# A change to a kernel

A Trainium2 kernel in raw Bass. Each change is traced through the code before it is run; then its result is given, and at the end why.

## The inputs

The reference program's inputs, by name, type and shape:

~~~text
L0_attn_x: float32 [8, 512, 256]
L0_attn_ln_w: float32 [256]
L0_attn_ln_b: float32 [256]
L0_attn_Wq: float32 [256, 256]
L0_attn_Wk: float32 [256, 256]
L0_attn_Wv: float32 [256, 512]
L0_attn_Wg: float32 [256, 512]
L0_attn_g_norm_w: float32 [128]
L0_attn_Wo: float32 [512, 256]
L0_ffn_wqkv: float32 [2, 256, 1536]
L0_ffn_q_scale: float32 [2, 64]
L0_ffn_k_scale: float32 [2, 64]
L0_ffn_wo: float32 [2, 512, 256]
L0_ffn_ln_g: float32 [2, 256]
L0_ffn_ln_b: float32 [2, 256]
L0_ffn_w1: float32 [2, 256, 1364]
L0_ffn_b1: float32 [2, 1364]
L0_ffn_w2: float32 [2, 682, 256]
L0_ffn_b2: float32 [2, 256]
L1_attn_W_DQ: float32 [256, 64]
L1_attn_W_UQ: float32 [64, 256]
L1_attn_W_QR: float32 [64, 128]
L1_attn_W_DKV: float32 [256, 64]
L1_attn_W_UK: float32 [64, 256]
L1_attn_W_UV: float32 [64, 256]
L1_attn_W_KR: float32 [256, 8]
L1_attn_W_O: float32 [256, 256]
L1_ffn_gate_w: float32 [256, 8]
L1_ffn_w1: float32 [8, 256, 1024]
L1_ffn_w2: float32 [8, 1024, 256]
~~~

## The kernel

This version passes the check below. Parts that the changes do not touch are left out, as marked.

~~~python
import concourse.bass as bass
from concourse import mybir
from contextlib import ExitStack
# ... lines 4 to 9 stand in the diff
P = 128
B, T, D = 8, 512, 256
NT = T // P
DC = D // P
# ... lines 14 to 16 left out
DEPTH, HEADS, DH, WINDOW = 2, 8, 64, 128
INNER = HEADS * DH
HID = 682
HCH = 120
NHC = 6
HSZ = [min(HCH, HID - HCH * c) for c in range(NHC)]
LH, LDH, LDR, LAT = 16, 16, 8, 64
LG = 4
# ... lines 25 to 30 stand in the diff
    else:
        j = [("curT", t) for t in range(NT)]
    j += [("v", t) for t in range(NT)]
    for t in range(NT):
# ... lines 35 to 38 left out
    j += [("S", u) for u in range(2 * NT)]
# ... lines 40 to 50 left out
def dve_jobs(l):
# ... lines 52 to 64 left out
    j += [("w2", t) for t in range(NT)]
    if l == 0:
        j += [("rout", t) for t in range(NT)]
    else:
        j += [("lat",), ("kr",)] + [("kc", g) for g in range(LG)] + [("lq", g) for g in range(LG)]
        for h in range(LH):
# ... lines 71 to 96 stand in the diff
    with ctx:
        def sb(name, shape, dt=F32):
            return ctx.enter_context(nc.sbuf_tensor(f"L{l}_{name}", shape, dt))
        def sem(name):
            return ctx.enter_context(nc.semaphore(f"L{l}_{name}"))
        W = {}
        first = (("rWqk", [P, DC, 512]), ("rWv", [P, DC, RV]), ("rWg", [P, DC, RV]), ("rWo", [P, RH, D]),
                 ("rln", [P, 2, DC]), ("rgn", [P, 1]), ("rC", [P, NT, 8, 32]), ("rS", [P, NT, 8, 2, 32]))
# ... lines 105 to 111 left out
        for n, shape in (second if l else first) + both + layer:
# ... lines 113 to 116 left out
        ident = sb("ident", [P, P])
# ... lines 118 to 121 left out
        x_tm = sb("x_tm", [P, NT, D])
        xn = sb("xn", [P, NT, D])
        cur = sb("cur", [P, NT, D])
        curT = sb("curT", [P, DC, T + 1])
# ... lines 126 to 132 left out
        s_tm = sb("s_tm", [P, NT, D])
        ARENA = 20480 + 2048
        arena = sb("arena", [P, ARENA])
        at = [0]
# ... lines 137 to 159 left out
        hT = qkT.rearrange("p c n -> p (c n)")[:, 0:NHC * T].rearrange("p (c n) -> p c n", c=NHC)
        gl = v_tm.rearrange("p t n -> p (t n)")[:, 0:2 * T].rearrange("p (b n) -> p b n", b=2)
        at[0] = 0
# ... lines 163 to 166 left out
        rm1 = view(2 * T).rearrange("p (b n) -> p b n", b=2)
        rm2 = view(2 * T).rearrange("p (b n) -> p b n", b=2)
        latT = view(2 * T).rearrange("p (b n) -> p b n", b=2)
        aT = view(LG * T).rearrange("p (g n) -> p g n", g=LG)
# ... lines 171 to 176 stand in the diff
        ssq = sb("ssq", [P, NT, 16])
        rinv = sb("rinv", [P, NT, 16])
        mx = sb("mx", [P, 2 * NT, 4])
        rsum = sb("rsum", [P, 2 * NT, 4])
# ... lines 181 to 183 left out
        rd = sb("rd", [P, NT, LH])
        rt = sb("rt", [P, 8, NT, E])
        rt1 = sb("rt1", [P, 8, NT])
        pA = [ctx.enter_context(nc.psum_tensor(f"L{l}_pA{i}", [P, 1024], F32)) for i in range(2)]
        pD = [ctx.enter_context(nc.psum_tensor(f"L{l}_pD{i}", [P, 1024], F32)) for i in range(2)]
        loaded = sem("loaded")
        const_p = sem("const_p")
        const_v = sem("const_v")
        per_batch = []
        def bsem(name):
            s = sem(name)
            per_batch.append(s)
            return s
        x_in = bsem("x_in")
        mmA = bsem("mmA")
        outA = bsem("outA")
        mmD = bsem("mmD")
        outD = bsem("outD")
        v_step = bsem("v_step")
# ... lines 203 to 205 left out
        rstd = bsem("rstd")
# ... lines 207 to 218 left out
        shifted = [bsem(f"shifted{t}") for t in range(NT)]
        fin_silu = bsem("fin_silu")
        x1_rdy = bsem("x1_rdy")
        stores = bsem("stores")
# ... lines 223 to 229 stand in the diff
        block = ctx.enter_context(nc.Block())
        names = list(W)
        @block.sync
        def _(sp):
# ... lines 234 to 244 stand in the diff
                    if t == 0:
                        sp.dma_start(hB[0:1, 0, :], I["zrow"]).then_inc(shifted[t], 16)
                    else:
# ... lines 248 to 273 stand in the diff
            def slotA(name):
                k = AJ[name]
                assert k == na[0], (name, k, na[0])
                na[0] += 1
                if k >= 2:
                    pe.wait_ge(outA, k - 1)
                return pA[k % 2]
            def slotD(name):
                k = DJ[name]
                assert k == nd[0], (name, k, nd[0])
                nd[0] += 1
                if k >= 2:
                    pe.wait_ge(outD, k - 1)
                return pD[k % 2]
# ... lines 288 to 300 left out
            def latent_attention():
# ... lines 302 to 304 left out
                xT = lambda c: curT[:, c, 1:T + 1]
# ... lines 306 to 326 left out
                def values(g):
                    pe.wait_ge(masked, 4 * g + 4)
                    pe.wait_ge(outA, AJ["lv", NT - 1] + 1)
                    ps = slotA(("av", g))
                    for kt, off in ((0, 0), (1, 512), (2, 1024), (3, 896)):
                        for i in range(4):
                            last = nc.tensor.matmul(ps[32 * i:32 * i + 32, kt * P:T], Vaug[:, kt, 4 * g + i, :],
                                                    Pl[:, g % 2, i, off:off + T - kt * P], start=(kt == 0), stop=(kt == NT - 1))
                    last.then_inc(mmA, 1)
                for g in range(LG):
                    pe.wait_ge(lq_rdy, g + 1)
                    pe.wait_ge(outD, DJ["kc", g] + 1)
                    for i in range(4):
# ... lines 340 to 345 left out
                        score(ps[:, 896:1024], 3).then_inc(mmD, 1)
                        ps = slotD(("s2", 4 * g + i))
                        score(ps[:, 0:256], 2).then_inc(mmD, 1)
# ... lines 349 to 351 left out
                pe.wait_ge(outA, AJ["av", LG - 1] + 1)
                for t in range(NT):
# ... lines 354 to 356 left out
                    last.then_inc(mmD, 1)
                for t in range(NT):
                    pe.wait_ge(outD, DJ["aTM", t] + 1)
                    transposes(("attnT", t), lambda c: attn[:, t, c * P:(c + 1) * P], DC)
                for t in range(NT):
                    pe.wait_ge(outA, AJ["attnT", t] + 1)
                    ps = slotD(("lo", t))
                    project(ps[:, 0:D], lambda c: attnT[:, c, tile_cols(t)], lambda c: W["lWo"][:, c, :], DC).then_inc(mmD, 1)
# ... lines 365 to 370 stand in the diff
            with pe.Fori(0, B):
                for t in range(NT if l else 0):
                    if t == 0:
                        pe.wait_ge(x_in, 48)
                    transposes(("curT", t), lambda c: cur[:, t, c * P:(c + 1) * P], DC)
                for t in range(0 if l else NT):
                    pe.wait_ge(norm, t + 1)
                    transposes(("xT", t), lambda c: xn[:, t, c * P:(c + 1) * P], DC)
# ... lines 379 to 381 left out
                for t in range(NT):
                    pe.wait_ge(outA, AJ["curT" if l else "xT", t] + 1)
                    ps = slotD(("qk", t))
                    project(ps[:, 0:512], shifted_lhs(t), lambda c: W["wqkv"][:, c, 0:512], DC)
                    project(ps[:, 512:1024], shifted_lhs(t), lambda c: W["wqkv"][:, c, 512:1024], DC).then_inc(mmD, 1)
                    ps = slotA(("v", t))
                    project(ps[:, 0:512], shifted_lhs(t), lambda c: W["wqkv"][:, c, 1024:1536], DC).then_inc(mmA, 1)
                for t in range(NT):
                    if l == 0:
                        zl = lambda c: zT[:, c, tile_cols(t)]
                        pe.wait_ge(outA, AJ["zaT", t] + 1)
                        ps = slotD(("rqk", t))
                        project(ps[:, 0:512], zl, lambda c: W["rWqk"][:, c, :], DC).then_inc(mmD, 1)
# ... lines 395 to 490 left out
                for t in range(NT):
# ... lines 492 to 494 left out
                    rows = [min(HCH, HSZ[c] + (c == NHC - 1)) for c in range(NHC)]
                    project(ps[:, 0:D], lambda c: hT[0:rows[c], c, tile_cols(t)], lambda c: W["w2"][0:rows[c], c, :], NHC).then_inc(mmD, 1)
# ... lines 497 to 507 left out
        def _(act):
            na = [0]
            def take(name):
                k = AJ[name]
                assert k == na[0], (name, k, na[0])
                na[0] += 1
                act.wait_ge(mmA, k + 1)
                return pA[k % 2]
# ... lines 516 to 524 left out
            def latent_attention():
# ... lines 526 to 536 left out
                for g in range(LG):
                    for i in range(4):
                        act.wait_ge(outD, DJ["s2", 4 * g + i] + 1)
                        ph = Pl[:, g % 2, i, :]
# ... lines 541 to 552 left out
            with act.Fori(0, B):
# ... lines 554 to 607 left out
                act.sem_inc(arrive, 1)
                act.wait_ge(go["act"], 1)
                act.sem_clear(go["act"])
        @block.gpsimd
        def _(pool):
            n = [0]
            def step(ins):
                n[0] += 1
                ins.then_inc(p_const, 1)
                pool.wait_ge(p_const, n[0])
            step(nc.gpsimd.memset(ident[:], 0.0))
            step(nc.gpsimd.affine_select(out=ident[:], in_=ident[:], compare_op=ALU.not_equal, fill=1.0, base=0,
                                         pattern=[[-1, P]], channel_multiplier=1))
            step(nc.gpsimd.tensor_copy(identb[:], ident[:]))
            step(nc.gpsimd.memset(tri[:], 1.0))
            step(nc.gpsimd.affine_select(out=tri[:], in_=tri[:], compare_op=ALU.is_ge, fill=0.0, base=0,
                                         pattern=[[1, P]], channel_multiplier=-1))
            step(nc.gpsimd.memset(maskw[:], 0.0))
            step(nc.gpsimd.affine_select(out=maskw[:, 0, :], in_=maskw[:, 0, :], compare_op=ALU.is_ge, fill=-1e30, base=0,
                                         pattern=[[1, P]], channel_multiplier=-1))
            step(nc.gpsimd.affine_select(out=maskw[:, 1, :], in_=maskw[:, 1, :], compare_op=ALU.is_ge, fill=-1e30, base=0,
                                         pattern=[[-1, P]], channel_multiplier=1))
            step(nc.gpsimd.memset(half[:], -0.5))
# ... lines 631 to 636 stand in the diff
            def rsqrt_tile(k):
                pool.wait_ge(var_rdy, k + 1)
                t = k % NT
                nc.gpsimd.tensor_tensor(rs[:, t:t + 1], ve[:, t:t + 1], half[:, 0:1], ALU.pow).then_inc(rstd, 1)
            with pool.Fori(0, B):
                for k in range(0 if l else 2 * NT):
                    rsqrt_tile(k)
                for t in range(NT):
                    pool.wait_ge(ssq_rdy, t + 1)
                    nc.gpsimd.tensor_tensor(rinv[:, t, :], ssq[:, t, :], half[:], ALU.pow)
                    nc.gpsimd.tensor_tensor(qk[:, t, :], qk[:, t, :], rot[:, t % 2, :], ALU.add).then_inc(rinv_rdy, 1)
                if l == 0:
                    for t in range(NT):
                        pool.wait_ge(outD, DJ["rqk", t] + 1)
                        nc.gpsimd.tensor_tensor(rqk[:, t, :], rqk[:, t, :], rot[:, t % 2, 0:512], ALU.add).then_inc(rqk_rdy, 1)
# ... lines 652 to 656 left out
                if l:
                    for t in range(NT):
                        rsqrt_tile(NT + t)
                    for g in range(LG):
                        pool.wait_ge(outD, DJ["lq", g] + 1)
                        nc.gpsimd.tensor_tensor(QT[:, g, :], rm1[:, g % 2, :], rm2[:, g % 2, :], ALU.add).then_inc(lq_rdy, 1)
                    for h in range(LH):
                        pool.wait_ge(lexp, h + 1)
                        ph = Pl[:, (h // 4) % 2, h % 4, :]
                        nc.gpsimd.tensor_tensor(ph[:, 0:P], ph[:, 0:P], tri[:], ALU.mult)
# ... lines 667 to 673 stand in the diff
        @block.vector
        def _(dve):
            nd, ns, nln = [0], [0], [0]
            def take(name):
                k = DJ[name]
                assert k == nd[0], (name, k, nd[0])
                nd[0] += 1
                dve.wait_ge(mmD, k + 1)
                return pD[k % 2]
            def step(ins):
                ns[0] += 1
                ins.then_inc(v_step, 1)
                dve.wait_ge(v_step, ns[0])
# ... lines 687 to 690 left out
            def ln_stats(t, parts):
# ... lines 692 to 695 left out
                nc.vector.tensor_scalar(ve[:, t:t + 1], mv[:, t, 1:2], EPS, None, ALU.add).then_inc(var_rdy, 1)
# ... lines 697 to 703 left out
            def latent_attention():
# ... lines 705 to 722 left out
                for g in range(LG):
# ... lines 724 to 727 left out
                    nc.vector.tensor_tensor(rm2[:, g % 2, :], ps[:, T:2 * T], W["lsin"][:], ALU.mult).then_inc(outD, 1)
                for h in range(LH):
                    g = h // 4
                    if g >= 2 and h % 4 == 0:
                        dve.wait_ge(mmA, AJ["av", g - 2] + 1)
                    ph = Pl[:, g % 2, h % 4, :]
                    ps = take(("s1", h))
                    nc.vector.tensor_scalar(ph[:, 0:1024], ps[:], 80.0, -80.0, ALU.min, ALU.max).then_inc(outD, 1)
                    ps = take(("s2", h))
                    nc.vector.tensor_scalar(ph[:, 1024:1280], ps[:, 0:256], 80.0, -80.0, ALU.min, ALU.max).then_inc(outD, 1)
                for t in range(NT):
# ... lines 739 to 741 left out
                    nc.vector.tensor_tensor(heads(attn[:, t, :], LH), pv[:, :, 0:LDH], per_head(rd[:, t, :], LDH), ALU.mult).then_inc(outD, 1)
                for t in range(NT):
                    ps = take(("lo", t))
                    nc.vector.tensor_copy(s2[:, t, :], ps[:, 0:D]).then_inc(outD, 1)
                ps = take(("rt",))
                lg = ps[:, 0:NT * E].rearrange("p (t e) -> p t e", t=NT)
                wide = lambda ap: ap.unsqueeze(2).broadcast_to((P, NT, E))
                step(nc.vector.tensor_reduce(rt1[:, 0], lg, AX.X, ALU.max))
                nc.vector.tensor_tensor(rt[:, 0], lg, wide(rt1[:, 0]), ALU.subtract).then_inc(outD, 1)
                dve.wait_ge(a_step, 1)
# ... lines 752 to 773 stand in the diff
                nc.vector.tensor_tensor(Ct[:, t], W["fC"][:, t], W["qks"][:, 0], ALU.mult)
                last = nc.vector.tensor_tensor(St[:, t], W["fS"][:, t], W["qks"][:, 1], ALU.mult)
            if l == 0:
                last = nc.vector.tensor_scalar(W["rWo"][:], W["rWo"][:], W["rgn"][:, 0:1], None, ALU.mult)
            last.then_inc(const_v, 1)
            dve.wait_ge(const_v, 1)
            with dve.Fori(0, B):
                dve.wait_ge(x_in, 48 if l else 16)
# ... lines 782 to 791 left out
                def scale_qk(t):
                    dve.wait_ge(rinv_rdy, t + 1)
                    nc.vector.tensor_tensor(heads(qk[:, t, :], 16), heads(qk[:, t, :], 16), per_head(rinv[:, t, :], DH), ALU.mult).then_inc(qk_rdy, 1)
# ... lines 795 to 829 left out
                        nc.vector.tensor_reduce(mx[:, u, :], heads(pA[AJ["S", u] % 2][:], 4)[:, :, lo:256], AX.X, ALU.max, negate=True).then_inc(mx_rdy, 1)
# ... lines 831 to 848 left out
                if l == 0:
                    def gate(t):
# ... lines 851 to 878 left out
                for t in range(NT):
                    ps = take(("wo", t))
                    nc.vector.tensor_tensor(cur[:, t, :], ps[:, 0:D], stream[:, t, :], ALU.add).then_inc(outD, 1)
# ... lines 882 to 887 left out
                for c in range(NHC):
                    n = HSZ[c]
                    ps = take(("a", c))
                    dve.wait_ge(outA, AJ["g", c] + 1)
                    nc.vector.scalar_tensor_tensor(out=hT[0:n, c, :], in0=ps[0:n, 0:T], scalar=W["b1"][0:n, 0, c:c + 1], in1=gl[0:n, c % 2, :],
                                                   op0=ALU.add, op1=ALU.mult).then_inc(outD, 1)
                for t in range(NT):
                    ps = take(("w2", t))
                    nc.vector.tensor_tensor(cur[:, t, :], ps[:, 0:D], cur[:, t, :], ALU.add).then_inc(outD, 1)
                if l == 0:
                    for t in range(NT):
                        ps = take(("rout", t))
                        nc.vector.tensor_tensor(s_tm[:, t, :], ps[:, 0:D], xn[:, t, :], ALU.add).then_inc(outD, 1)
                if l:
                    latent_attention()
# ... lines 903 to 985 stand in the diff
                            pe.wait_ge(trc, w)
                        for c in range(FC):
                            last = nc.tensor.transpose(pt[:, c * P:(c + 1) * P], h[:, w % 2, c * P:(c + 1) * P], ident[:])
                        last.then_inc(tr, 1)
# ... lines 990 to 1077 stand in the diff
    ang = (np.arange(T, dtype=f)[:, None] * inv.astype(f)).astype(np.float64)
    gamma = 1.0 - 2.0 ** (-5.0 - np.arange(RH))
    rC = np.zeros((T, 8, 32))
    rS = np.zeros((T, 8, 2, 32))
# ... lines 1082 to 1090 left out
    base = (hi.astype(np.float64) + 0.4 * DH) / (1.4 * DH)
# ... lines 1092 to 1111 left out
def arrange(a):
# ... lines 1113 to 1126 left out
    w2 = np.zeros((HCH, DEPTH, NHC, D), np.float32)
# ... lines 1128 to 1161 left out
def kernel(**inputs):
# ... lines 1163 to 1169 left out
    ins = {k: nc.dram_tensor(f"in_{k}", v.shape, _mybir.dt.from_np(v.dtype), kind="ExternalInput").ap() for k, v in arrays.items()}
# ... lines 1171 to 1174 left out
~~~

## The check

Each version is built for the chip and then run in the instruction-level simulator with its race detector on. The run must end, and the outputs must be finite and agree with the reference within bounds. A version can fail by a data race, a semaphore race, a deadlock, NaN or inf, wrong values, a read of memory that it has not written, or a refusal by the build. The simulator fills memory that was never written with NaN and refuses most reads of bytes that still belong to an earlier tile. The race detector takes semaphore waits and drains, with what follows from them, as order. Queue order serves between TensorE's matmuls and transposes, except in the row-tile case below; on another engine it does not order a compute instruction's write after an earlier compute instruction's read, whatever the distance. It also counts as data races, when nothing orders them, two engines on one PSUM bank and 32-partition quadrant, reads included; two matmuls from different row tiles of one tiling mode into one bank and quadrant; and two Pool instructions in which different Q7 cores both read or both write the same 16 partitions, the cores being counted from each operand's start partition. A wait on an engine's compute instruction covers its earlier compute instructions. Most reads of SBUF or PSUM bytes last written under another tensor's name are refused, padding included.

## Change 1, to the kernel above

~~~diff
--- before.py
+++ after.py
@@ -4,6 +4,7 @@
 import numpy as np
 F32 = mybir.dt.float32
 BF16 = mybir.dt.bfloat16
+I32 = mybir.dt.int32
 ALU = mybir.AluOpType
 ACT = mybir.ActivationFunctionType
 AX = mybir.AxisListType
@@ -25,6 +26,11 @@
 SQ24 = float(np.sqrt(np.float32(LDH + LDR)))
 E, F = 8, 1024
 FC = F // P
+TOPK = 2
+REG = B * T + P
+NTILES = (B * T * TOPK + E * (P - 1)) // P + 1
+UNROLL = 12
+assert NTILES % UNROLL == 0
 def act_jobs(l):
     if l == 0:
         j = [("xT", t) for t in range(NT)] + [("zaT", t) for t in range(NT)]
@@ -71,26 +77,30 @@
             j += [("s1", h), ("s2", h)]
         j += [("aTM", t) for t in range(NT)]
         j += [("lo", t) for t in range(NT)]
-        j += [("rt",)]
+        j += [("rt",), ("rank",)]
     return j
 def place(h):
     return 2 * (h % 2) + h // 2
 def build(nc, I, O):
     x_d = I["x"].rearrange("b (t p) c -> b p t c", p=P)
     out_d = O.rearrange("b (t p) c -> (b t) p c", p=P)
-    scratch = lambda n, s: nc.dram_tensor(n, s, F32, kind="Internal").ap()
-    x1_s = scratch("x1_s", [B, P, NT, D])
-    s2_s = scratch("s2_s", [B, P, NT, D])
-    cw_s = scratch("cw_s", [B, P, NT, E])
-    x1T_s = scratch("x1T_s", [B, P, NT, DC, P])
-    moe_s = scratch("moe_s", [B * NT, P, D])
-    cur_s = scratch("cur_s", [B, P, NT, D])
-    s_s = scratch("s_s", [B, P, NT, D])
-    block_layer(nc, I, 0, x_d, cur_s, s_s, x1_s, s2_s, cw_s, x1T_s)
-    block_layer(nc, I, 1, x_d, cur_s, s_s, x1_s, s2_s, cw_s, x1T_s)
-    block_moe(nc, I, x1T_s, cw_s, moe_s)
-    block_out(nc, x1_s, s2_s, moe_s, out_d)
-def block_layer(nc, I, l, x_d, cur_s, s_s, x1_s, s2_s, cw_s, x1T_s):
+    scratch = lambda n, s, dt=F32: nc.dram_tensor(n, s, dt, kind="Internal").ap()
+    S = {
+        "cur": scratch("cur_s", [B, P, NT, D]),
+        "s": scratch("s_s", [B, P, NT, D]),
+        "x1": scratch("x1_s", [B, P, NT, D]),
+        "s2": scratch("s2_s", [B, P, NT, D]),
+        "route": scratch("route_s", [B, P, 4, NT]),
+        "count": scratch("count_s", [P, E]),
+        "rows": scratch("rows_s", [E * REG + P, D]),
+        "tile": scratch("tile_s", [P, 3, E]),
+        "y": scratch("y_s", [NTILES * P, D]),
+    }
+    block_layer(nc, I, 0, x_d, S)
+    block_layer(nc, I, 1, x_d, S)
+    block_moe(nc, I, S)
+    block_out(nc, S, out_d)
+def block_layer(nc, I, l, x_d, S):
     AJ = {n: i for i, n in enumerate(act_jobs(l))}
     DJ = {n: i for i, n in enumerate(dve_jobs(l))}
     ctx = ExitStack()
@@ -171,6 +181,15 @@
         if l:
             Vaug = sb("Vaug", [P, NT, LH, 32])
             iota8 = sb("iota8", [P, NT, E])
+            region = sb("region", [P, NT, E])
+            before = sb("before", [P, P])
+            ones = sb("ones", [P, P])
+            zrows = sb("zrows", [P, D])
+            counts = sb("counts", [P, NT + 1, E])
+            counts_i = sb("counts_i", [P, E], I32)
+            route = sb("route", [P, 4, NT])
+            rows_i = sb("rows_i", [P, 2 * NT], I32)
+            zero_in = sem("zero_in")
         attn = z
         attnT = zT
         s2 = s_tm
@@ -223,7 +242,9 @@
         lq_rdy = bsem("lq_rdy")
         lexp = bsem("lexp")
         masked = bsem("masked")
-        cw_rdy = bsem("cw_rdy")
+        chosen = bsem("chosen")
+        rows_rdy = bsem("rows_rdy")
+        scattered = bsem("scattered")
         arrive = bsem("arrive")
         p_const = sem("p_const")
         go = {e: sem("go_" + e) for e in ("pe", "act", "dve", "pool")}
@@ -234,11 +255,13 @@
             for n in names:
                 sp.dma_start(W[n][:], source[n]).then_inc(loaded, 16)
             sp.wait_ge(const_v, 1)
+            if l:
+                sp.dma_start(S["rows"][E * REG:E * REG + P, :], zrows[:]).then_inc(zero_in, 16)
             with sp.Fori(0, B) as b:
                 sp.dma_start(x_tm[:], x_d[b]).then_inc(x_in, 16)
                 if l:
-                    sp.dma_start(cur[:], cur_s[b]).then_inc(x_in, 16)
-                    sp.dma_start(s_tm[:], s_s[b]).then_inc(x_in, 16)
+                    sp.dma_start(cur[:], S["cur"][b]).then_inc(x_in, 16)
+                    sp.dma_start(s_tm[:], S["s"][b]).then_inc(x_in, 16)
                 for t in range(NT):
                     sp.wait_ge(outD, DJ["wo", t] + 1)
                     sp.dma_start(hB[1:P, t, :], cur[0:P - 1, t, P:D]).then_inc(shifted[t], 16)
@@ -248,26 +271,29 @@
                         sp.dma_start(hB[0:1, t, :], cur[P - 1:P, t - 1, P:D]).then_inc(shifted[t], 16)
                 if l == 0:
                     sp.wait_ge(outD, DJ["w2", NT - 1] + 1)
-                    sp.dma_start(cur_s[b], cur[:]).then_inc(stores, 16)
+                    sp.dma_start(S["cur"][b], cur[:]).then_inc(stores, 16)
                     sp.wait_ge(outD, DJ["rout", NT - 1] + 1)
-                    sp.dma_start(s_s[b], s_tm[:]).then_inc(stores, 16)
+                    sp.dma_start(S["s"][b], s_tm[:]).then_inc(stores, 16)
                     sp.wait_ge(stores, 32)
                 else:
                     sp.wait_ge(x1_rdy, NT)
-                    sp.dma_start(x1_s[b], x_tm[:]).then_inc(stores, 16)
-                    for t in range(NT):
-                        sp.wait_ge(outA, AJ["x1T", t] + 1)
-                        sp.dma_start(x1T_s[b][:, t], curT[:, :, 1 + P * t:1 + P * (t + 1)]).then_inc(stores, 16)
+                    sp.dma_start(S["x1"][b], x_tm[:]).then_inc(stores, 16)
                     sp.wait_ge(outD, DJ["lo", NT - 1] + 1)
-                    sp.dma_start(s2_s[b], s2[:]).then_inc(stores, 16)
-                    sp.wait_ge(cw_rdy, 1)
-                    sp.dma_start(cw_s[b], rt[:, 7]).then_inc(stores, 16)
-                    sp.wait_ge(stores, 16 * (3 + NT))
+                    sp.dma_start(S["s2"][b], s2[:]).then_inc(stores, 16)
+                    sp.wait_ge(outD, DJ["rank",] + 1)
+                    sp.dma_start(S["route"][b], route[:]).then_inc(stores, 16)
+                    sp.wait_ge(stores, 16 * 3)
                 sp.wait_ge(arrive, 4)
                 for s in per_batch:
                     sp.sem_clear(s)
                 for g in go.values():
                     sp.sem_inc(g, 1)
+            if l:
+                sp.dma_start(S["count"], counts[:, 0, :]).then_inc(zero_in, 16)
+                for e in range(E):
+                    end = sp.value_load(counts_i[0:1, e:e + 1], min_val=0, max_val=B * T)
+                    sp.dma_start(S["rows"][bass.ds(end + e * REG, P), :], zrows[:]).then_inc(zero_in, 16)
+                sp.wait_ge(zero_in, 16 * (E + 2))
         @block.tensor
         def _(pe):
             na, nd = [0], [0]
@@ -365,6 +391,11 @@
                 ps = slotD(("rt",))
                 for t in range(NT):
                     last = project(ps[:, t * E:(t + 1) * E], lambda c: curT[:, c, 1 + t * P:1 + (t + 1) * P], lambda c: W["gw"][:, c, :], DC)
+                last.then_inc(mmD, 1)
+                pe.wait_ge(chosen, 1)
+                ps = slotD(("rank",))
+                for i, m in enumerate((before, ones)):
+                    last = nc.tensor.matmul(ps[:, i * NT * E:(i + 1) * NT * E], m[:], rt[:, 3].rearrange("p t e -> p (t e)"), start=True, stop=True)
                 last.then_inc(mmD, 1)
             pe.wait_ge(loaded, 16 * len(names))
             pe.wait_ge(const_v, 1)
@@ -631,6 +662,12 @@
             if l:
                 for e in range(E):
                     step(nc.gpsimd.memset(iota8[:, :, e:e + 1], float(E - e)))
+                    step(nc.gpsimd.memset(region[:, :, e:e + 1], float(e * REG)))
+                step(nc.gpsimd.memset(ones[:], 1.0))
+                step(nc.gpsimd.memset(zrows[:], 0.0))
+                step(nc.gpsimd.memset(counts[:], 0.0))
+                step(nc.gpsimd.affine_select(out=before[:], in_=ones[:], compare_op=ALU.is_ge, fill=0.0, base=-1,
+                                             pattern=[[1, P]], channel_multiplier=-1))
                 step(nc.gpsimd.memset(Vaug[:], 0.0))
                 step(nc.gpsimd.memset(Vaug[:, :, :, LDH:LDH + 1], 1.0))
             nc.gpsimd.memset(curT[:, :, 0:1], 0.0).then_inc(const_p, 1)
@@ -667,7 +704,16 @@
                         nc.gpsimd.tensor_tensor(ph[:, 512:640], ph[:, 512:640], tri[:], ALU.mult)
                         pair = ph[:, 896:1152].rearrange("p (a n) -> p a n", a=2)
                         nc.gpsimd.tensor_tensor(pair, pair, tri[:].unsqueeze(1).broadcast_to((P, 2, P)), ALU.mult).then_inc(masked, 1)
-                pool.wait_ge(masked, LH) if l else pool.wait_ge(rstd, 3 * NT)
+                if l:
+                    pool.wait_ge(rows_rdy, 1)
+                    for k in range(TOPK):
+                        for t in range(NT):
+                            nc.gpsimd.indirect_dma_start(out=S["rows"], out_offset=bass.IndirectOffsetOnAxis(ap=rows_i[:, k * NT + t:k * NT + t + 1], axis=0),
+                                                         in_=xn[:, t, :], in_offset=None).then_inc(scattered, 16)
+                    pool.wait_ge(scattered, 16 * TOPK * NT)
+                    pool.wait_ge(masked, LH)
+                else:
+                    pool.wait_ge(rstd, 3 * NT)
                 pool.sem_inc(arrive, 1)
                 pool.wait_ge(go["pool"], 1)
                 pool.sem_clear(go["pool"])
@@ -752,22 +798,33 @@
                 step(nc.vector.tensor_reduce(rt1[:, 1], rt[:, 1], AX.X, ALU.add))
                 step(nc.vector.reciprocal(rt1[:, 2], rt1[:, 1]))
                 step(nc.vector.tensor_tensor(rt[:, 2], rt[:, 1], wide(rt1[:, 2]), ALU.mult))
-                for k in range(2):
-                    step(nc.vector.tensor_reduce(rt1[:, 3], rt[:, 2], AX.X, ALU.max))
-                    step(nc.vector.tensor_tensor(rt[:, 3], rt[:, 2], wide(rt1[:, 3]), ALU.is_equal))
+                for k in range(TOPK):
+                    best = rt1[:, 3 + k]
+                    step(nc.vector.tensor_reduce(best, rt[:, 2], AX.X, ALU.max))
+                    step(nc.vector.tensor_tensor(rt[:, 3], rt[:, 2], wide(best), ALU.is_equal))
                     step(nc.vector.tensor_tensor(rt[:, 4], rt[:, 3], iota8[:], ALU.mult))
-                    step(nc.vector.tensor_reduce(rt1[:, 4], rt[:, 4], AX.X, ALU.max))
-                    step(nc.vector.tensor_tensor(rt[:, 5 + k], iota8[:], wide(rt1[:, 4]), ALU.is_equal))
+                    step(nc.vector.tensor_reduce(rt1[:, 5], rt[:, 4], AX.X, ALU.max))
+                    step(nc.vector.tensor_tensor(rt[:, 5 + k], iota8[:], wide(rt1[:, 5]), ALU.is_equal))
                     if k == 0:
-                        step(nc.vector.tensor_tensor(rt[:, 7], rt[:, 5], wide(rt1[:, 3]), ALU.mult))
-                        step(nc.vector.tensor_copy(rt1[:, 5], rt1[:, 3]))
                         step(nc.vector.scalar_tensor_tensor(out=rt[:, 2], in0=rt[:, 5], scalar=-4.0, in1=rt[:, 2], op0=ALU.mult, op1=ALU.add))
-                step(nc.vector.tensor_tensor(rt[:, 6], rt[:, 6], wide(rt1[:, 3]), ALU.mult))
-                step(nc.vector.tensor_tensor(rt[:, 7], rt[:, 7], rt[:, 6], ALU.add))
-                step(nc.vector.tensor_tensor(rt1[:, 6], rt1[:, 5], rt1[:, 3], ALU.add))
+                nc.vector.tensor_tensor(rt[:, 3], rt[:, 5], rt[:, 6], ALU.add).then_inc(chosen, 1)
+                step(nc.vector.tensor_tensor(rt1[:, 6], rt1[:, 3], rt1[:, 4], ALU.add))
                 step(nc.vector.reciprocal(rt1[:, 7], rt1[:, 6]))
-                nc.vector.tensor_tensor(rt[:, 7], rt[:, 7], wide(rt1[:, 7]), ALU.mult).then_inc(cw_rdy, 1)
-                dve.wait_ge(cw_rdy, 1)
+                step(nc.vector.tensor_tensor(route[:, 2:4, :], rt1[:, 3:5], rt1[:, 7:8].broadcast_to((P, 2, NT)), ALU.mult))
+                ps = take(("rank",))
+                rank = ps[:, 0:NT * E].rearrange("p (t e) -> p t e", t=NT)
+                total = ps[:, NT * E:2 * NT * E].rearrange("p (t e) -> p t e", t=NT)
+                for t in range(NT):
+                    step(nc.vector.tensor_tensor(counts[:, t + 1], total[:, t], counts[:, t], ALU.add))
+                step(nc.vector.tensor_tensor(rt[:, 1], rank, counts[:, 0:NT], ALU.add))
+                step(nc.vector.tensor_tensor(rt[:, 2], rt[:, 1], region[:], ALU.add))
+                for k in range(TOPK):
+                    step(nc.vector.tensor_tensor(rt[:, 4], rt[:, 2], rt[:, 5 + k], ALU.mult))
+                    step(nc.vector.tensor_reduce(route[:, k, :], rt[:, 4], AX.X, ALU.add))
+                nc.vector.tensor_copy(rows_i[:], route[:, 0:2, :].rearrange("p k t -> p (k t)")).then_inc(rows_rdy, 1)
+                step(nc.vector.tensor_copy(counts[:, 0], counts[:, NT]))
+                nc.vector.tensor_copy(counts_i[:], counts[:, 0]).then_inc(outD, 1)
+                dve.wait_ge(outD, DJ["rank",] + 1)
             dve.wait_ge(loaded, 16 * len(names))
             dve.wait_ge(const_p, 1)
             for t in range(NT):
@@ -903,83 +960,130 @@
                 dve.sem_inc(arrive, 1)
                 dve.wait_ge(go["dve"], 1)
                 dve.sem_clear(go["dve"])
-def block_moe(nc, I, x1T_s, cw_s, moe_s):
+def block_moe(nc, I, S):
     ctx = ExitStack()
     with ctx:
         def sb(name, shape, dt=F32):
-            return ctx.enter_context(nc.sbuf_tensor(name, shape, dt))
+            return ctx.enter_context(nc.sbuf_tensor("m_" + name, shape, dt))
         def sem(name):
-            return ctx.enter_context(nc.semaphore(name))
-        w1 = sb("m_w1", [P, E, DC, F])
-        w2 = sb("m_w2", [P, E, FC, D])
-        ident = sb("m_ident", [P, P])
-        xT = sb("m_xT", [P, DC, P])
-        cw = sb("m_cw", [P, E])
-        h = sb("m_h", [P, 2, F])
-        hT = sb("m_hT", [P, 2, F])
-        acc = sb("m_acc", [P, 2, D])
-        ph = [ctx.enter_context(nc.psum_tensor(f"mh{i}", [P, F], F32)) for i in range(2)]
-        pt = ctx.enter_context(nc.psum_tensor("mt", [P, F], F32))
-        py = [ctx.enter_context(nc.psum_tensor(f"my{i}", [P, 512], F32)) for i in range(2)]
-        wl = sem("m_wl")
-        idr = sem("m_idr")
-        zero = sem("m_zero")
-        per_tile = []
+            return ctx.enter_context(nc.semaphore("m_" + name))
+        w1 = sb("w1", [P, E, DC, F])
+        w2 = sb("w2", [P, E, FC, D])
+        ident = sb("ident", [P, P])
+        xin = sb("xin", [P, UNROLL, D])
+        xT = sb("xT", [P, 2, DC, P])
+        h = sb("h", [P, 2, F])
+        hT = sb("hT", [P, 2, F])
+        y = sb("y", [P, 2, D])
+        cnt = sb("cnt", [P, E])
+        k128 = sb("k128", [P, B * T // P])
+        full = sb("full", [P, E, B * T // P])
+        tl = sb("tl", [P, E])
+        end = sb("end", [P, E + 1])
+        jot = sb("jot", [P, NTILES])
+        past = sb("past", [P, NTILES, E])
+        tmp = sb("tmp", [P, NTILES, E])
+        ex = sb("ex", [P, NTILES])
+        start = sb("start", [P, NTILES])
+        row = sb("row", [P, 2, NTILES])
+        ex_i = sb("ex_i", [P, NTILES], I32)
+        row_i = sb("row_i", [P, NTILES], I32)
+        shift = sb("shift", [P, 3, E])
+        ph = [ctx.enter_context(nc.psum_tensor(f"m_ph{i}", [P, F], F32)) for i in range(2)]
+        pt = ctx.enter_context(nc.psum_tensor("m_pt", [P, F], F32))
+        px = ctx.enter_context(nc.psum_tensor("m_px", [P, 512], F32))
+        py = ctx.enter_context(nc.psum_tensor("m_py", [P, 512], F32))
+        wl = sem("wl")
+        cl = sem("cl")
+        const = sem("const")
+        p_const = sem("p_const")
+        v_step = sem("v_step")
+        table = sem("table")
+        t_out = sem("t_out")
+        per_loop = []
         def bsem(name):
             s = sem(name)
-            per_tile.append(s)
+            per_loop.append(s)
             return s
-        xin = bsem("m_xin")
-        up = bsem("m_up")
-        gel = bsem("m_gel")
-        tr = bsem("m_tr")
-        trc = bsem("m_trc")
-        dn = bsem("m_dn")
-        ac = bsem("m_ac")
-        st = bsem("m_st")
-        arrive = bsem("m_arrive")
-        go = {e: sem("m_go_" + e) for e in ("pe", "act", "dve")}
+        xl = [bsem(f"xl{u}") for u in range(UNROLL)]
+        xt = bsem("xt")
+        xtc = bsem("xtc")
+        up = bsem("up")
+        gel = bsem("gel")
+        tr = bsem("tr")
+        trc = bsem("trc")
+        dn = bsem("dn")
+        yc = bsem("yc")
+        st = bsem("st")
+        arrive = bsem("arrive")
+        go = {e: sem("go_" + e) for e in ("pe", "act", "dve")}
         block = ctx.enter_context(nc.Block())
-        NTILES = B * NT
+        NK = B * T // P
         @block.gpsimd
         def _(pool):
-            nc.gpsimd.memset(ident[:], 0.0).then_inc(zero, 1)
-            pool.wait_ge(zero, 1)
-            nc.gpsimd.affine_select(out=ident[:], in_=ident[:], compare_op=ALU.not_equal, fill=1.0, base=0,
-                                    pattern=[[-1, P]], channel_multiplier=1).then_inc(idr, 1)
+            n = [0]
+            def step(ins):
+                n[0] += 1
+                ins.then_inc(p_const, 1)
+                pool.wait_ge(p_const, n[0])
+            step(nc.gpsimd.memset(ident[:], 0.0))
+            step(nc.gpsimd.affine_select(out=ident[:], in_=ident[:], compare_op=ALU.not_equal, fill=1.0, base=0,
+                                         pattern=[[-1, P]], channel_multiplier=1))
+            step(nc.gpsimd.iota(k128[:], [[P, NK]], base=0, channel_multiplier=0, allow_small_or_imprecise_dtypes=True))
+            step(nc.gpsimd.iota(shift[:, 1], [[REG, E]], base=0, channel_multiplier=0, allow_small_or_imprecise_dtypes=True))
+            nc.gpsimd.iota(jot[:], [[1, NTILES]], base=0, channel_multiplier=0, allow_small_or_imprecise_dtypes=True).then_inc(const, 1)
         @block.sync
         def _(sp):
+            sp.dma_start(cnt[:], S["count"]).then_inc(cl, 16)
             for e in range(E):
                 sp.dma_start(w1[:, e], I["m_w1"][e]).then_inc(wl, 16)
                 sp.dma_start(w2[:, e], I["m_w2"][e]).then_inc(wl, 16)
-            with sp.Fori(0, B) as b:
-                for t in range(NT):
-                    sp.dma_start(xT[:], x1T_s[b][:, t]).then_inc(xin, 16)
-                    sp.dma_start(cw[:], cw_s[b][:, t]).then_inc(xin, 16)
-                    sp.wait_ge(ac, E)
-                    sp.dma_start(moe_s[b * NT + t], acc[:, (E - 1) % 2, :]).then_inc(st, 16)
-                    sp.wait_ge(st, 16)
-                    sp.wait_ge(arrive, 3)
-                    for s in per_tile:
-                        sp.sem_clear(s)
-                    for g in go.values():
-                        sp.sem_inc(g, 1)
+            sp.wait_ge(table, 1)
+            sp.dma_start(S["tile"], shift[:]).then_inc(t_out, 16)
+            with sp.Fori(0, NTILES // UNROLL) as it:
+                for u in range(UNROLL):
+                    r = sp.value_load(row_i[0:1, bass.ds(it * UNROLL + u, 1)], min_val=0, max_val=E * REG)
+                    sp.dma_start(xin[:, u, :], S["rows"][bass.ds(r, P), :]).then_inc(xl[u], 16)
+                for u in range(UNROLL):
+                    sp.wait_ge(yc, u + 1)
+                    sp.dma_start(S["y"][bass.ds((it * UNROLL + u) * P, P), :], y[:, u % 2, :]).then_inc(st, 16)
+                sp.wait_ge(st, 16 * UNROLL)
+                sp.wait_ge(arrive, 3)
+                for s in per_loop:
+                    sp.sem_clear(s)
+                for g in go.values():
+                    sp.sem_inc(g, 1)
+            sp.wait_ge(t_out, 16)
         @block.tensor
         def _(pe):
             pe.wait_ge(wl, 32 * E)
-            pe.wait_ge(idr, 1)
-            with pe.Fori(0, NTILES):
-                pe.wait_ge(xin, 32)
-                for u in range(E + 2):
-                    if u < E:
+            pe.wait_ge(const, 1)
+            pe.wait_ge(table, 1)
+            with pe.Fori(0, NTILES // UNROLL) as it:
+                e = [None] * UNROLL
+                def transpose_x(u):
+                    pe.wait_ge(xl[u], 16)
+                    if u >= 1:
+                        pe.wait_ge(xtc, u)
+                    for c in range(DC):
+                        last = nc.tensor.transpose(px[:, c * P:(c + 1) * P], xin[:, u, c * P:(c + 1) * P], ident[:])
+                    last.then_inc(xt, 1)
+                transpose_x(0)
+                for u in range(UNROLL + 2):
+                    if u < UNROLL:
+                        e[u] = pe.value_load(ex_i[0:1, bass.ds(it * UNROLL + u, 1)], min_val=0, max_val=E - 1)
+                        pe.wait_ge(xtc, u + 1)
                         if u >= 2:
                             pe.wait_ge(gel, u - 1)
                         for c in range(DC):
                             for n in range(2):
-                                last = nc.tensor.matmul(ph[u % 2][:, n * 512:(n + 1) * 512], xT[:, c, :], w1[:, u, c, n * 512:(n + 1) * 512],
+                                last = nc.tensor.matmul(ph[u % 2][:, n * 512:(n + 1) * 512], xT[:, u % 2, c, :],
+                                                        w1[:, bass.ds(e[u], 1), c, n * 512:(n + 1) * 512],
                                                         start=(c == 0), stop=(c == DC - 1))
                         last.then_inc(up, 1)
-                    if 1 <= u <= E:
+                    if u + 1 < UNROLL:
+                        transpose_x(u + 1)
+                    if 1 <= u <= UNROLL:
                         w = u - 1
                         pe.wait_ge(gel, w + 1)
                         if w >= 1:
@@ -990,88 +1094,164 @@
                     if u >= 2:
                         w = u - 2
                         pe.wait_ge(trc, w + 1)
-                        if w >= 2:
-                            pe.wait_ge(ac, w - 1)
+                        if w >= 1:
+                            pe.wait_ge(yc, w)
                         for c in range(FC):
-                            last = nc.tensor.matmul(py[w % 2][:, 0:D], hT[:, w % 2, c * P:(c + 1) * P], w2[:, w, c, :], start=(c == 0), stop=(c == FC - 1))
+                            last = nc.tensor.matmul(py[:, 0:D], hT[:, w % 2, c * P:(c + 1) * P], w2[:, bass.ds(e[w], 1), c, :],
+                                                    start=(c == 0), stop=(c == FC - 1))
                         last.then_inc(dn, 1)
                 pe.sem_inc(arrive, 1)
                 pe.wait_ge(go["pe"], 1)
                 pe.sem_clear(go["pe"])
         @block.scalar
         def _(act):
-            with act.Fori(0, NTILES):
-                for w in range(E):
-                    act.wait_ge(up, w + 1)
-                    if w >= 2:
-                        act.wait_ge(tr, w - 1)
-                    nc.scalar.activation(h[:, w % 2, :], ph[w % 2][:], ACT.Gelu).then_inc(gel, 1)
-                act.wait_ge(gel, E)
+            with act.Fori(0, NTILES // UNROLL):
+                for u in range(UNROLL + 2):
+                    if u < UNROLL:
+                        act.wait_ge(up, u + 1)
+                        if u >= 2:
+                            act.wait_ge(tr, u - 1)
+                        nc.scalar.activation(h[:, u % 2, :], ph[u % 2][:], ACT.Gelu).then_inc(gel, 1)
+                    if u >= 2:
+                        w = u - 2
+                        act.wait_ge(dn, w + 1)
+                        if w >= 2:
+                            act.wait_ge(st, 16 * (w - 1))
+                        nc.scalar.copy(y[:, w % 2, :], py[:, 0:D]).then_inc(yc, 1)
+                act.wait_ge(yc, UNROLL)
                 act.sem_inc(arrive, 1)
                 act.wait_ge(go["act"], 1)
                 act.sem_clear(go["act"])
         @block.vector
         def _(dve):
-            with dve.Fori(0, NTILES):
-                dve.wait_ge(xin, 32)
-                for u in range(E + 1):
-                    if u < E:
-                        dve.wait_ge(tr, u + 1)
+            n = [0]
+            def step(ins):
+                n[0] += 1
+                ins.then_inc(v_step, 1)
+                dve.wait_ge(v_step, n[0])
+            by_expert = lambda ap: ap.unsqueeze(1).broadcast_to((P, NTILES, E))
+            dve.wait_ge(const, 1)
+            dve.wait_ge(cl, 16)
+            step(nc.vector.tensor_tensor(full[:], cnt[:].unsqueeze(2).broadcast_to((P, E, NK)), k128[:].unsqueeze(1).broadcast_to((P, E, NK)), ALU.is_gt))
+            step(nc.vector.tensor_reduce(tl[:], full[:], AX.X, ALU.add))
+            step(nc.vector.memset(end[:, 0:1], 0.0))
+            for e in range(E):
+                step(nc.vector.tensor_tensor(end[:, e + 1:e + 2], end[:, e:e + 1], tl[:, e:e + 1], ALU.add))
+            step(nc.vector.tensor_tensor(past[:], jot[:].unsqueeze(2).broadcast_to((P, NTILES, E)), by_expert(end[:, 1:E + 1]), ALU.is_ge))
+            step(nc.vector.tensor_reduce(ex[:], past[:], AX.X, ALU.add))
+            step(nc.vector.tensor_tensor(tmp[:], past[:], by_expert(tl[:]), ALU.mult))
+            step(nc.vector.tensor_reduce(start[:], tmp[:], AX.X, ALU.add))
+            step(nc.vector.tensor_tensor(start[:], jot[:], start[:], ALU.subtract))
+            step(nc.vector.tensor_scalar(row[:, 0], ex[:], float(REG), None, ALU.mult))
+            step(nc.vector.scalar_tensor_tensor(out=row[:, 1], in0=start[:], scalar=float(P), in1=row[:, 0], op0=ALU.mult, op1=ALU.add))
+            step(nc.vector.tensor_scalar(row_i[:], row[:, 1], float(E * REG), None, ALU.min))
+            step(nc.vector.tensor_scalar(ex_i[:], ex[:], float(E - 1), None, ALU.min))
+            step(nc.vector.tensor_scalar(shift[:, 2], end[:, 0:E], float(P), None, ALU.mult))
+            nc.vector.tensor_tensor(shift[:, 0], shift[:, 2], shift[:, 1], ALU.subtract).then_inc(table, 1)
+            with dve.Fori(0, NTILES // UNROLL):
+                for u in range(UNROLL + 1):
+                    if u < UNROLL:
+                        dve.wait_ge(xt, u + 1)
                         if u >= 2:
-                            dve.wait_ge(dn, u - 1)
-                        nc.vector.tensor_copy(hT[:, u % 2, :], pt[:]).then_inc(trc, 1)
+                            dve.wait_ge(up, u - 1)
+                        nc.vector.tensor_copy(xT[:, u % 2, :, :].rearrange("p c n -> p (c n)"), px[:, 0:D]).then_inc(xtc, 1)
                     if u >= 1:
                         w = u - 1
-                        dve.wait_ge(dn, w + 1)
-                        if w == 0:
-                            nc.vector.tensor_scalar(acc[:, 0, :], py[0][:, 0:D], cw[:, 0:1], None, ALU.mult).then_inc(ac, 1)
-                        else:
-                            dve.wait_ge(ac, w)
-                            nc.vector.scalar_tensor_tensor(out=acc[:, w % 2, :], in0=py[w % 2][:, 0:D], scalar=cw[:, w:w + 1], in1=acc[:, 1 - w % 2, :],
-                                                           op0=ALU.mult, op1=ALU.add).then_inc(ac, 1)
+                        dve.wait_ge(tr, w + 1)
+                        if w >= 2:
+                            dve.wait_ge(dn, w - 1)
+                        nc.vector.tensor_copy(hT[:, w % 2, :], pt[:]).then_inc(trc, 1)
+                dve.wait_ge(trc, UNROLL)
                 dve.sem_inc(arrive, 1)
                 dve.wait_ge(go["dve"], 1)
                 dve.sem_clear(go["dve"])
-def block_out(nc, x1_s, s2_s, moe_s, out_d):
+def block_out(nc, S, out_d):
     ctx = ExitStack()
     with ctx:
         def sb(name, shape, dt=F32):
-            return ctx.enter_context(nc.sbuf_tensor(name, shape, dt))
+            return ctx.enter_context(nc.sbuf_tensor("o_" + name, shape, dt))
         def sem(name):
-            return ctx.enter_context(nc.semaphore(name))
-        y = [sb(f"o_y{b}", [P, NT, D]) for b in range(B)]
-        s = [sb(f"o_s{b}", [P, NT, D]) for b in range(B)]
-        x = [sb(f"o_x{b}", [P, NT, D]) for b in range(B)]
-        fetched = [sem(f"o_in{b}") for b in range(B)]
-        gate = sem("o_gate")
-        prod = sem("o_prod")
-        sums = sem("o_sum")
-        stored = sem("o_st")
+            return ctx.enter_context(nc.semaphore("o_" + name))
+        NB = 2
+        yk = [sb(f"y{b}", [P, TOPK, NT, D]) for b in range(B)]
+        s = [sb(f"s{i}", [P, NT, D]) for i in range(NB)]
+        x = [sb(f"x{i}", [P, NT, D]) for i in range(NB)]
+        gated = [sb(f"g{i}", [P, NT, D]) for i in range(NB)]
+        shift = sb("shift", [P, 3, E])
+        route = sb("route", [P, B, 4, NT])
+        rows = sb("rows", [P, B, 2 * NT])
+        over = sb("over", [P, B, 2 * NT])
+        step_e = sb("step_e", [P, E])
+        rows_i = sb("rows_i", [P, B, 2 * NT], I32)
+        fetched = [sem(f"in{b}") for b in range(B)]
+        gathered = [sem(f"gath{b}") for b in range(B)]
+        tables_in = sem("tables_in")
+        v_step = sem("v_step")
+        rows_rdy = sem("rows_rdy")
+        mixed = sem("mixed")
+        gate = sem("gate")
+        sums = sem("sum")
+        stored = sem("st")
         block = ctx.enter_context(nc.Block())
-        moe_v = moe_s.rearrange("(b t) p c -> b p t c", t=NT)
         out_v = out_d.rearrange("(b t) p c -> b p t c", t=NT)
         @block.sync
         def _(sp):
+            sp.dma_start(shift[:], S["tile"]).then_inc(tables_in, 16)
+            sp.dma_start(route[:], S["route"].rearrange("b p k t -> p b k t")).then_inc(tables_in, 16)
+            for b in range(B + NB):
+                if b >= NB:
+                    sp.wait_ge(sums, b - NB + 1)
+                    sp.dma_start(out_v[b - NB], x[b % NB][:]).then_inc(stored, 16)
+                if b < B:
+                    if b >= NB:
+                        sp.wait_ge(stored, 16 * (b - NB + 1))
+                    sp.dma_start(s[b % NB][:], S["s2"][b]).then_inc(fetched[b], 16)
+                    sp.dma_start(x[b % NB][:], S["x1"][b]).then_inc(fetched[b], 16)
+            sp.wait_ge(stored, 16 * B)
+        @block.gpsimd
+        def _(pool):
+            pool.wait_ge(rows_rdy, 1)
             for b in range(B):
-                sp.dma_start(y[b][:], moe_v[b]).then_inc(fetched[b], 16)
-                sp.dma_start(s[b][:], s2_s[b]).then_inc(fetched[b], 16)
-                sp.dma_start(x[b][:], x1_s[b]).then_inc(fetched[b], 16)
-            for b in range(B):
-                sp.wait_ge(sums, b + 1)
-                sp.dma_start(out_v[b], x[b][:]).then_inc(stored, 16)
-            sp.wait_ge(stored, 16 * B)
+                for k in range(TOPK):
+                    for t in range(NT):
+                        nc.gpsimd.indirect_dma_start(out=yk[b][:, k, t, :], out_offset=None, in_=S["y"],
+                                                     in_offset=bass.IndirectOffsetOnAxis(ap=rows_i[:, b, k * NT + t:k * NT + t + 1], axis=0))\
+                            .then_inc(gathered[b], 16)
         @block.scalar
         def _(act):
             for b in range(B):
-                act.wait_ge(fetched[b], 48)
-                nc.scalar.activation(y[b][:], y[b][:], ACT.Silu).then_inc(gate, 1)
+                act.wait_ge(mixed, b + 1)
+                nc.scalar.activation(gated[b % NB][:], yk[b][:, 0], ACT.Silu).then_inc(gate, 1)
         @block.vector
         def _(dve):
+            n = [0]
+            def step(ins):
+                n[0] += 1
+                ins.then_inc(v_step, 1)
+                dve.wait_ge(v_step, n[0])
+            dve.wait_ge(tables_in, 32)
+            step(nc.vector.tensor_tensor(step_e[:, 1:E], shift[:, 0, 1:E], shift[:, 0, 0:E - 1], ALU.subtract))
+            step(nc.vector.tensor_scalar(rows[:], route[:, :, 0:2, :].rearrange("p b k t -> p b (k t)"), shift[:, 0, 0:1], None, ALU.add))
+            for e in range(1, E):
+                step(nc.vector.tensor_scalar(over[:], route[:, :, 0:2, :].rearrange("p b k t -> p b (k t)"), float(e * REG), step_e[:, e:e + 1], ALU.is_ge, ALU.mult))
+                step(nc.vector.tensor_tensor(rows[:], rows[:], over[:], ALU.add))
+            nc.vector.tensor_copy(rows_i[:], rows[:]).then_inc(rows_rdy, 1)
+            def mix(b):
+                dve.wait_ge(gathered[b], 16 * TOPK * NT)
+                for t in range(NT):
+                    step(nc.vector.tensor_scalar(yk[b][:, 0, t, :], yk[b][:, 0, t, :], route[:, b, 2, t:t + 1], None, ALU.mult))
+                for t in range(NT):
+                    last = nc.vector.scalar_tensor_tensor(out=yk[b][:, 0, t, :], in0=yk[b][:, 1, t, :], scalar=route[:, b, 3, t:t + 1], in1=yk[b][:, 0, t, :],
+                                                          op0=ALU.mult, op1=ALU.add)
+                last.then_inc(mixed, 1)
+            mix(0)
             for b in range(B):
+                if b + 1 < B:
+                    mix(b + 1)
                 dve.wait_ge(gate, b + 1)
-                nc.vector.tensor_tensor(y[b][:], y[b][:], s[b][:], ALU.mult).then_inc(prod, 1)
-                dve.wait_ge(prod, b + 1)
-                nc.vector.tensor_tensor(x[b][:], x[b][:], y[b][:], ALU.add).then_inc(sums, 1)
+                dve.wait_ge(fetched[b], 32)
+                step(nc.vector.tensor_tensor(gated[b % NB][:], gated[b % NB][:], s[b % NB][:], ALU.mult))
+                nc.vector.tensor_tensor(x[b % NB][:], x[b % NB][:], gated[b % NB][:], ALU.add).then_inc(sums, 1)
 def tables():
     f = np.float32
     inv = 1.0 / 10000.0 ** (np.arange(0, RDK, 2, dtype=np.float64) / RDK)
~~~

### Trace

1. The diff, in order.
- Constants: I32, TOPK=2, REG=4096+128=4224, NTILES, UNROLL=12. `dve_jobs(1)` gains `("rank",)`.
- `build`: a dict `S` of DRAM scratch, with rows, count, tile, y and route new.
- Layer 1: new SBUF tiles (region, before, ones, zrows, counts, counts_i, route, rows_i), and semaphores zero_in, chosen, rows_rdy, scattered.
- Sync: zero-row DMA first, route store, counts and zero tails at the end; the x1T stores go.
- Tensor: a rank matmul pair into a pD slot.
- Pool: constants, then eight indirect scatters from `xn`.
- Vector: routing and ranks.
- `block_moe`: rewritten over 72 tiles, UNROLL 12, with xin, xT, h, hT, y; banks ph, pt, px, py; semaphores xl[u], xt, xtc, up, gel, tr, trc, dn, yc, st.
- `block_out`: indirect gathers, mixing, two slots for s, x and gated.

2. Sizes. NTILES = (8192+1016)//128+1 = 72, and 72%12 = 0. MoE PSUM is ph 2×2 banks, pt 2, px 1, py 1, which is 8 exactly. MoE SBUF is about 65536+65536+12288+8192+8192 plus small tiles, roughly 170 KB, clear of the limit. Layer 1 grows by about 2.5 KB; its total cannot be formed from the printed lines.

3. Is the rank right? `before` keeps where i−p−1≥0, so before[p,i]=1 for p<i, and the matmul gives the count of earlier partitions. `ones` gives tile totals. `counts[:, t+1]` = total + `counts[:, t]`, and `counts[:, 0]` carries to the next batch. Both matmuls use start=True on disjoint columns of one bank, and neither accumulates further, so cleared bits do no harm. `rt[:, 3]` is read by TensorE after `chosen`, and Vector writes it no more in that batch. Closed.

4. Job accounting. `("rank",)` comes last in DJ; `slotD` and `take` follow ("rt",). `outD` rises on `counts_i`, after the stepped route and counts writes, so Sync's `wait_ge(outD, DJ["rank",] + 1)` covers route. `stores` is waited at its full total of 48. Closed.

5. Scatter. Pool waits `rows_rdy`, issues eight DMAs on `scattered`, then waits for all 128. Rows are distinct: each (expert, rank) pair is unique, and the first zero DMA lies at rows E*REG and up, beyond every region. Whether `xn` holds the expert input at that time depends on lines left out. Zero tails are issued after the last `arrive`, and `zero_in` is waited at 160 = 16*(8+2). `zrows` is written before const_p, hence before const_v. Closed as far as printed.

6. Tile table. `full` counts k with cnt > 128k, which is ceil(cnt/128). A tile past the end has ex=8 and row clamped to 33792, where zero rows stand. A last partial tile reads at most to count+127, inside the zero tail. `row_i` and `ex_i` precede `table`, which Sync and TensorE wait on. The int32 copies come from exact fp32 integers. Closed.

7. MoE input side. Each xin slot has its own `xl[u]`. px is single: transpose u waits `xtc` ≥ u. xT[u%2] is rewritten at u≥2 after `up` ≥ u−1, meaning matmul u−2 is done. For u=2: up≥1, good. ph[u%2] waits gel ≥ u−1; h waits tr ≥ u−1; hT waits dn ≥ w−1; pt waits trc ≥ w; py waits yc ≥ w. All of these count one engine's in-order instructions.

8. Can this cycle lock? TensorE at u=2 posts up 3, x transpose 3, tr 2 and dn 1. ACT at u=2 does gel 3, then waits dn 1, then yc 1. TensorE at u=3 needs yc≥1 before dn 2, which is given. Vector at u=2 needs xt 3 (posted at TensorE u=1), then tr 2. The tail trips u=12 and 13 only drain. No cycle.

9. The output slots. Scalar: `if w >= 2: act.wait_ge(st, 16 * (w - 1))`, then writes `y[:, w % 2, :]`, incrementing yc. Sync: for u, `sp.wait_ge(yc, u + 1)` then the store `y[:, u % 2, :]` with `.then_inc(st, 16)`, with no wait on st until `sp.wait_ge(st, 16 * UNROLL)`. Which increments can meet ACT's wait at w=2, `st >= 16`? Copies 0 and 1 set yc to 2 with no wait on st, so Sync may issue store 0 and store 1 back to back. Both add to `st`. The sixteen counts may be, say, ten from store 0 and six from store 1.

10. Does queue order on Sync rescue it? The Trainium skill's DMA page says the engines of one DMA finish independently, that completion is not FIFO per issuing engine, and that two DMAs in flight on one semaphore let a wait for 16·(k+1) pass before DMA k has landed; it asks for one semaphore per in-flight slot. So at w=2 ACT may overwrite y[:, 0] while store 0 still reads it. The same holds at w=3 (st≥32 with stores 0, 1, 2 possibly out) and to w=11 (st≥160). `xl` and `shifted` are split per slot, but `st` is not, and no other wait orders store w−2 before copy w: `dn` and `up` say nothing of stores. The suspicion stands.

11. Other DMA counts. `cl`, `wl`, `tables_in`, `fetched[b]` and `gathered[b]` are waited at full totals. In `block_out`, `stored ≥ 16*(b-NB+1)` is waited when exactly b−NB+1 stores have been issued, so it is a total. `t_out` has one DMA.

12. `block_out` slots. ACT writes gated[b%2] after mixed ≥ b+1, raised in Vector's trip b−1, behind the product and sum of trip b−2 on that queue; the wait covers them. s and x reload after the store of x. All 72 tiles of S["y"] are written before gathers. Closed.

13. Operand shape: `w1[:, bass.ds(e[u], 1), c, ...]` gives a [P,1,512] moving operand against a [P,512] output, equal element counts; builder treatment is unknown.

14. Weighing: the arithmetic and engine chains hold in the printed lines. The one definite defect is `st`, an intermediate wait that increments of two outstanding stores can meet, exposing y's slot as a consequence. It is structural from the first loop trip. The forecast is a semaphore race, reported ahead of the data overwrite it permits.

Verdict before the run: it fails with a semaphore race (chance of passing: 24 in 100).

### Result

The version failed with a semaphore race.

~~~text
SemaphoreRace: Pool (I-3257) drains, which waits for semaphore $182  to reach 1024, the software DGE's count for the DMAs it queued on it, but the semaphore is at 0 after being decremented or cleared without a dma_reset: on hardware Pool is still waiting (dma_reset the semaphore before clearing it).
~~~

## Trying a fix

Pool's drain expects $182 at 1024 and finds 0. Software-DGE DMAs in a loop with a cleared semaphore are Pool's scatters: 2 * 4 DMAs of 16 give 128 per batch, and 8 batches give 1024. So $182 is likely `scattered`. Change 1 makes it with `bsem`, so Sync's `sp.sem_clear(s)` zeroes it each batch while the software DGE keeps counting. The trace's step 5 checked only one batch's 128. A repair can keep every increment and give Pool a growing threshold. A Python loop on Pool supplies constants 128 * (b + 1) without a register wait or a reset call. `gathered[b]` is never cleared. Steps 9 and 10 found a separate fault, mended too: two stores share `st`, so it becomes one semaphore per slot of `y`.

~~~diff
--- before.py
+++ after.py
@@ -245,5 +245,5 @@
         chosen = bsem("chosen")
         rows_rdy = bsem("rows_rdy")
-        scattered = bsem("scattered")
+        scattered = sem("scattered")
         arrive = bsem("arrive")
         p_const = sem("p_const")
@@ -676,5 +676,5 @@
                 t = k % NT
                 nc.gpsimd.tensor_tensor(rs[:, t:t + 1], ve[:, t:t + 1], half[:, 0:1], ALU.pow).then_inc(rstd, 1)
-            with pool.Fori(0, B):
+            for b in range(B):
                 for k in range(0 if l else 2 * NT):
                     rsqrt_tile(k)
@@ -711,5 +711,5 @@
                             nc.gpsimd.indirect_dma_start(out=S["rows"], out_offset=bass.IndirectOffsetOnAxis(ap=rows_i[:, k * NT + t:k * NT + t + 1], axis=0),
                                                          in_=xn[:, t, :], in_offset=None).then_inc(scattered, 16)
-                    pool.wait_ge(scattered, 16 * TOPK * NT)
+                    pool.wait_ge(scattered, 16 * TOPK * NT * (b + 1))
                     pool.wait_ge(masked, LH)
                 else:
@@ -1015,5 +1015,5 @@
         dn = bsem("dn")
         yc = bsem("yc")
-        st = bsem("st")
+        st = [bsem(f"st{i}") for i in range(2)]
         arrive = bsem("arrive")
         go = {e: sem("go_" + e) for e in ("pe", "act", "dve")}
@@ -1047,6 +1047,7 @@
                 for u in range(UNROLL):
                     sp.wait_ge(yc, u + 1)
-                    sp.dma_start(S["y"][bass.ds((it * UNROLL + u) * P, P), :], y[:, u % 2, :]).then_inc(st, 16)
-                sp.wait_ge(st, 16 * UNROLL)
+                    sp.dma_start(S["y"][bass.ds((it * UNROLL + u) * P, P), :], y[:, u % 2, :]).then_inc(st[u % 2], 16)
+                for i in range(2):
+                    sp.wait_ge(st[i], 16 * (UNROLL // 2))
                 sp.wait_ge(arrive, 3)
                 for s in per_loop:
@@ -1117,5 +1118,5 @@
                         act.wait_ge(dn, w + 1)
                         if w >= 2:
-                            act.wait_ge(st, 16 * (w - 1))
+                            act.wait_ge(st[w % 2], 16 * (w // 2))
                         nc.scalar.copy(y[:, w % 2, :], py[:, 0:D]).then_inc(yc, 1)
                 act.wait_ge(yc, UNROLL)
~~~

`scattered` now climbs to 1024 uncleared, and each batch waits for all scatters so far. Store w is issued only after copy w, hence after the wait on `st[w % 2]`, so only counted increments can meet it; six stores per slot total 96. Unrolling Pool's eight batches lengthens its program, and left-out lines in that body must suit a Python loop. The main remaining risk is a hidden fault, such as how the detector treats concurrent indirect scatters into `S["rows"]`. Chance of passing: 70 in 100.

The patched version passed the check.

The pass bears out that keeping `scattered` uncleared, with thresholds growing to 1024, cures the reported fault without adding order. It gives up only Pool's `Fori`: its body is emitted eight times. That the left-out lines of that body suit a Python loop was a guess, which the pass supports. The `st` hunks were run only together with the others, so the run does not prove their need; the patched version was not run on a chip.

## Why change 1 failed

The rule comes from the message: a semaphore that the software DGE counts on has to be dma_reset before it is cleared. Before the change, the printed DMAs of each batch were all issued by Sync, so clearing their semaphores in `per_batch` broke no such count. By the message, "on hardware Pool is still waiting", so a chip would be harmed too.

The trace in hindsight. The forecast of a semaphore race came true by another cause than the one it gave: steps 9 and 10 blamed `st`, while the message counts Pool's DMAs.

Step 5 had the right lines, "waits for all 128", yet closed without following `bsem` into `per_batch` and `sp.sem_clear(s)`. Step 11 lists "Other DMA counts" and omits `scattered`.

Step 14 is false in "The one definite defect is `st`": the cleared `scattered` is a defect, and the one reported.

The `st` suspicion itself holds by rule. Store 1's increments are ordered neither after the wait for 16 nor after store 0's increments, which that wait is meant to count. No run tested it alone; the patched version does not have it, since `st[u % 2]` gives each slot of `y` its own semaphore.

Step 5 left `xn` to unprinted lines, and step 13 left the operand shape to the builder. The patched version changes neither, so its pass supports both in the build and the simulator.

To carry over. When a change adds DMAs issued from Pool inside a loop, check whether their semaphore is in a list that is cleared each trip: by the message, the software DGE's count runs on past a clear made without a dma_reset.
